# A change to a kernel

A Trainium2 kernel in Tile for eight cores. Each change is traced through the code before it is run; then its result is given, and at the end why.

## The inputs

From the reference program:

~~~python
kernel_name = 'mk_decoder_postln_d1_seqx_r8_867dbf'
~~~

The reference program's inputs, by name, type and shape, before any split over the cores:

~~~text
x: bfloat16 [64, 64, 128]
ctx_1024: bfloat16 [64, 64, 128]
L0_attn_W_in: bfloat16 [512, 128]
L0_attn_conv_w: bfloat16 [256, 1, 3]
L0_attn_conv_b: bfloat16 [256]
L0_attn_W_dt: bfloat16 [256, 256]
L0_attn_A_proj: bfloat16 [256, 256]
L0_attn_B_proj: bfloat16 [256, 256]
L0_attn_C_proj: bfloat16 [256, 256]
L0_attn_W_out: bfloat16 [128, 256]
L0_xattn_ln_m_g: bfloat16 [128]
L0_xattn_ln_m_b: bfloat16 [128]
L0_xattn_ln_l_g: bfloat16 [128]
L0_xattn_ln_l_b: bfloat16 [128]
L0_xattn_Wq: bfloat16 [128, 1024]
L0_xattn_Wkv: bfloat16 [128, 2048]
L0_xattn_Wout: bfloat16 [1024, 128]
L0_ffn_router_w: bfloat16 [32, 128]
L0_ffn_router_bias: bfloat16 [32]
L0_ffn_gate_w: bfloat16 [32, 128, 128]
L0_ffn_up_w: bfloat16 [32, 128, 128]
L0_ffn_down_w: bfloat16 [32, 128, 128]
L0_ffn_sgate_w: bfloat16 [512, 128]
L0_ffn_sup_w: bfloat16 [512, 128]
L0_ffn_sdown_w: bfloat16 [128, 512]
~~~

## The kernel

This version passes the check below.

~~~python
from contextlib import ExitStack
import concourse.bass as bass
from concourse import mybir
from concourse.masks import make_identity
BF = mybir.dt.bfloat16
F32 = mybir.dt.float32
ACT = mybir.ActivationFunctionType
ALU = mybir.AluOpType
AX = mybir.AxisListType
ALL = ("core_a", "core_b", "hbm")
GROUPS = [list(range(8))]
P = 128
E = 32
EPS = 1e-5
def input_shard_spec():
    return {
        "x": (ALL, None, None),
        "ctx_1024": (ALL, None, None),
        "L0_xattn_Wq": (None, ALL),
        "L0_xattn_Wout": (ALL, None),
        "L0_ffn_gate_w": (ALL, None, None),
        "L0_ffn_up_w": (ALL, None, None),
        "L0_ffn_down_w": (ALL, None, None),
    }
def kernel(tc, ins, outs):
    nc = tc.nc
    with ExitStack() as st:
        st.enter_context(nc.allow_low_precision("bf16 pipeline"))
        st.enter_context(tc.manual_schedule(engines={mybir.EngineType.Activation}))
        _body(tc, nc, ins, outs, st)
def _body(tc, nc, ins, outs, st):
    V, S, G, T, SY = nc.vector, nc.scalar, nc.gpsimd, nc.tensor, nc.sync
    pid = SY.partition_id()
    con = st.enter_context(tc.tile_pool(name="con", bufs=1))
    wk = st.enter_context(tc.tile_pool(name="wk", bufs=2))
    psp = st.enter_context(tc.tile_pool(name="psp", bufs=6, space=bass.MemoryType.PSUM))
    psacc = st.enter_context(tc.tile_pool(name="psacc", bufs=2, space=bass.MemoryType.PSUM))
    cnt = [0]
    def C(shape, dt=BF):
        cnt[0] += 1
        return con.tile(shape, dt, name=f"c{cnt[0]}", tag=f"c{cnt[0]}")
    def W(shape, tag, dt=BF, bufs=None):
        cnt[0] += 1
        kw = {} if bufs is None else {"bufs": bufs}
        return wk.tile(shape, dt, name=f"{tag}{cnt[0]}", tag=tag, **kw)
    def PS(shape, dt=F32):
        cnt[0] += 1
        return psp.tile(list(shape), dt, name=f"ps{cnt[0]}", tag="ps")
    x_sb = C([P, 4, P])
    SY.dma_start(out=x_sb[:], in_=ins["x"].rearrange("(t b) s d -> (b s) t d", b=2))
    win_sb = C([P, 4, P])
    S.dma_start(out=win_sb[:], in_=ins["L0_attn_W_in"].rearrange("(c p) i -> p c i", p=P))
    cw_sb = C([P, 2, 3])
    SY.dma_start(out=cw_sb[:], in_=ins["L0_attn_conv_w"].rearrange("(c p) o k -> p c (o k)", p=P))
    cbr = C([1, 2, P])
    G.dma_start(out=cbr[:], in_=ins["L0_attn_conv_b"].rearrange("(o c p) -> o c p", o=1, p=P))
    wdt_sb = C([P, 2, 256])
    S.dma_start(out=wdt_sb[:], in_=ins["L0_attn_W_dt"].rearrange("(c p) i -> p c i", p=P))
    a_sb = C([P, 2, 256])
    SY.dma_start(out=a_sb[:], in_=ins["L0_attn_A_proj"].rearrange("(c p) i -> p c i", p=P))
    b_sb = C([P, 2, 256])
    S.dma_start(out=b_sb[:], in_=ins["L0_attn_B_proj"].rearrange("(c p) i -> p c i", p=P))
    wqkv_sb = C([P, 3, P])
    SY.dma_start(out=wqkv_sb[:, 0, :], in_=ins["L0_xattn_Wq"][:, :])
    SY.dma_start(out=wqkv_sb[:, 1, :], in_=ins["L0_xattn_Wkv"][:, bass.ds(pid * P, P)])
    SY.dma_start(out=wqkv_sb[:, 2, :], in_=ins["L0_xattn_Wkv"][:, bass.ds(pid * P + 1024, P)])
    wout_sb = C([P, P])
    SY.dma_start(out=wout_sb[:], in_=ins["L0_xattn_Wout"][:, :])
    c_sb = C([P, 2, 256])
    SY.dma_start(out=c_sb[:], in_=ins["L0_attn_C_proj"].rearrange("(c p) i -> p c i", p=P))
    wo_sb = C([P, 256])
    SY.dma_start(out=wo_sb[:], in_=ins["L0_attn_W_out"][:, :])
    ctx_sb = C([P, 4, P])
    cx = ins["ctx_1024"].rearrange("(t b) s d -> s t b d", b=2)
    SY.dma_start(out=ctx_sb[0:64, :, :], in_=cx[:, :, 1, :])
    SY.dma_start(out=ctx_sb[64:128, :, :], in_=cx[:, :, 0, :])
    gb_sb = C([P, 4, P])
    for i, n in enumerate(["ln_m_g", "ln_m_b", "ln_l_g", "ln_l_b"]):
        G.dma_start(out=gb_sb[:, i, :], in_=ins["L0_xattn_" + n][:].unsqueeze(0).to_broadcast([P, P]))
    moe_sb = C([P, 12, P])
    for i, n in enumerate(["gate_w", "up_w", "down_w"]):
        SY.dma_start(out=moe_sb[:, 4 * i:4 * i + 4, :], in_=ins["L0_ffn_" + n].rearrange("e h d -> h e d"))
    rw_sb = C([E, P])
    SY.dma_start(out=rw_sb[:], in_=ins["L0_ffn_router_w"][:, :])
    rb_sb = C([P, E])
    G.dma_start(out=rb_sb[:], in_=ins["L0_ffn_router_bias"][:].unsqueeze(0).to_broadcast([P, E]))
    sg_sb = C([P, 4, P])
    SY.dma_start(out=sg_sb[:], in_=ins["L0_ffn_sgate_w"].rearrange("(c p) d -> p c d", p=P))
    su_sb = C([P, 4, P])
    SY.dma_start(out=su_sb[:], in_=ins["L0_ffn_sup_w"].rearrange("(c p) d -> p c d", p=P))
    sd_sb = C([P, 512])
    SY.dma_start(out=sd_sb[:], in_=ins["L0_ffn_sdown_w"][:, :])
    idb = C([P, P])
    make_identity(nc, idb[:])
    onesb = C([P, 256])
    V.memset(onesb[:], 1.0)
    xTp = C([P, 8, 66])
    V.memset(xTp[:], 0.0)
    idf = C([P, P], F32)
    V.tensor_copy(idf[:], idb[:])
    smask = C([P, 8, 65])
    G.memset(smask[:], 1.0)
    G.memset(smask[:, :, 0:1], 0.0)
    dA = [C([P, 8, 64], F32) for _ in range(2)]
    ux = [C([P, 8, 65]) for _ in range(2)]
    for h in range(2):
        G.memset(dA[h][:], 0.0)
        G.memset(ux[h][:], 1.0)
    pbl = C([P, 2])
    G.partition_broadcast(pbl[:], onesb[0:1, 0:2], channels=P)
    cwf = C([P, 2, 3], F32)
    V.tensor_copy(cwf[:], cw_sb[:])
    def transp(out_sb, srcs, eng, np_in=P):
        n = len(srcs)
        ps = PS((P, n, np_in), BF)
        for i, s in enumerate(srcs):
            T.transpose(ps[:, i, :], s, idb[:np_in, :np_in])
        (V.tensor_copy if eng == "v" else S.copy)(out_sb, ps[:])
    S.preload_act_table_set("natural_log_exp_and_others")
    ea_sb = C([P, 2, 256])
    for h in range(2):
        psx = PS((P, 2, P), BF)
        for t in range(2):
            T.transpose(psx[:, t, :], x_sb[:, 2 * h + t, :], idb[:])
        V.tensor_copy(xTp[:, 4 * h:4 * h + 4, 1:65], psx[:].rearrange("p t (b s) -> p (t b) s", b=2))
    wc = C([P, 2, 3, P])
    for c in range(2):
        for k in range(3):
            V.tensor_scalar(wc[:, c, k, :], win_sb[:, c, :], cwf[:, c, k:k + 1], None, ALU.mult)
    winT = C([P, 8, P])
    transp(winT[:, 0:3, :], [wc[:, 0, k, :] for k in range(3)], "v")
    transp(winT[:, 3:6, :], [wc[:, 1, k, :] for k in range(3)], "v")
    S.activation(ea_sb[:], a_sb[:], ACT.Exp)
    transp(winT[:, 6:8, :], [win_sb[:, 2, :], win_sb[:, 3, :]], "s")
    def sq(out_sb, w, eng):
        transp(out_sb, [w[:, dc, rc * P:(rc + 1) * P] for rc in range(2) for dc in range(2)], eng)
    wdtT, aT, bT, woT = C([P, 4, P]), C([P, 4, P]), C([P, 4, P]), C([P, 2, P])
    sq(wdtT[:], wdt_sb, "v")
    sq(aT[:], ea_sb, "s")
    sq(bT[:], b_sb, "s")
    u, z, dl, dBu, xs, ds, zd, y = ([None, None] for _ in range(8))
    def m_silu(h):
        ps = PS((P, 2, 256))
        xx = xTp[:, 4 * h:4 * h + 4, :]
        for c in range(2):
            for k in range(3):
                T.matmul(ps[:, c, :], lhsT=winT[:, 3 * c + k, :], rhs=xx[:, :, k:k + 64], start=(k == 0), stop=False)
            T.matmul(ps[:, c, :], lhsT=cbr[0:1, c, :], rhs=onesb[0:1, :], start=False, stop=True)
        u[h] = C([P, 2, 256])
        S.activation(u[h][:], ps[:], ACT.Silu)
    def m_soft(h):
        ps = PS((P, 2, 256))
        for rc in range(2):
            for dc in range(2):
                T.matmul(ps[:, rc, :], lhsT=wdtT[:, 2 * dc + rc, :], rhs=u[h][:, dc, :], start=(dc == 0), stop=(dc == 1))
        dl[h] = C([P, 2, 256])
        S.activation(dl[h][:], ps[:], ACT.Softplus)
    def m_z(h):
        ps = PS((P, 2, 256))
        for c in range(2):
            T.matmul(ps[:, c, :], lhsT=winT[:, 6 + c, :], rhs=xTp[:, 4 * h:4 * h + 4, 1:65], start=True, stop=True)
        z[h] = C([P, 2, 256])
        S.copy(z[h][:], ps[:])
    def m_ab(h):
        pa, pb = PS((P, 2, 256)), PS((P, 2, 256))
        for w, ps in ((aT, pa), (bT, pb)):
            for dc in range(2):
                for rc in range(2):
                    T.matmul(ps[:, dc, :], lhsT=w[:, 2 * rc + dc, :], rhs=dl[h][:, rc, :], start=(rc == 0), stop=(rc == 1))
        S.activation(dA[h][:, :, 1:64], pa[:].rearrange("p c (b s) -> p (c b) s", s=64)[:, :, 1:64], ACT.Exp, scale=-1.0)
        dBu[h] = W([P, 2, 256], "pr", F32, bufs=4)
        V.tensor_tensor(dBu[h][:], pb[:], u[h][:], ALU.mult)
        xs[h] = C([P, 2, 256])
        V.tensor_tensor_scan(xs[h][:].rearrange("p c f -> p (c f)"), dA[h][:].rearrange("p r s -> p (r s)"),
                             dBu[h][:].rearrange("p c f -> p (c f)"), 0.0, ALU.mult, ALU.add)
        V.tensor_tensor(ux[h][:, :, 1:65], u[h][:].rearrange("p c (b s) -> p (c b) s", s=64),
                        xs[h][:].rearrange("p c (b s) -> p (c b) s", s=64), ALU.mult)
        ds[h] = C([P, 8, 65])
        V.tensor_tensor_scan(ds[h][:].rearrange("p r s -> p (r s)"), smask[:].rearrange("p r s -> p (r s)"),
                             ux[h][:].rearrange("p r s -> p (r s)"), 0.0, ALU.mult, ALU.add)
        zd[h] = C([P, 2, 256])
        V.tensor_tensor(zd[h][:].rearrange("p c (b s) -> p (c b) s", s=64), ds[h][:, :, 1:65],
                        z[h][:].rearrange("p c (b s) -> p (c b) s", s=64), ALU.mult)
    def ln_stats(src, name, extra=False):
        st6 = W([P, 2, 6], "st6", F32)
        mv = W([P, 2, 2], "mv", F32)
        for t in range(2):
            V.bn_stats(st6[:, t, :], src[:, t, :])
        for t in range(2):
            V.bn_aggr(mv[:, t, :], st6[:, t, :])
        n = 2 if extra else 1
        ve = W([P, n, 2], "ve", F32)
        rs = W([P, n, 2], "rs", F32)
        V.tensor_scalar(ve[:, 0, :], mv[:, :, 1], EPS, None, ALU.add)
        if extra:
            V.tensor_scalar(ve[:, 1, :], mv[:, :, 1], 1.0 + EPS, EPS * EPS, ALU.mult, ALU.add)
        S.activation(ve[:], ve[:], ACT.Ln)
        S.activation(rs[:], ve[:], ACT.Exp, scale=-0.5)
        return mv, rs
    KV = [C([P, 2, 2, P]) for _ in range(2)]
    kvT = [C([P, 4, P]) for _ in range(2)]
    x1 = [C([P, 2, P], F32) for _ in range(2)]
    def m_out(h):
        ps = PS((P, 2, 256))
        y[h] = C([P, 2, 256])
        for rc in range(2):
            for dc in range(2):
                T.matmul(ps[:, rc, :], lhsT=c_sb[:, dc, rc * P:(rc + 1) * P], rhs=xs[h][:, dc, :], start=(dc == 0), stop=(dc == 1))
        V.tensor_tensor(y[h][:], ps[:], zd[h][:], ALU.mult)
        po = PS((P, 2, P))
        xx = xTp[:, 4 * h:4 * h + 4, 1:65]
        for t in range(2):
            T.matmul(po[:, t, :], lhsT=xc[h][:, t, :], rhs=idb[:], start=True, stop=False)
            for rc in range(2):
                T.matmul(po[:, t, :], lhsT=y[h][:, rc, t * P:(t + 1) * P], rhs=woT[:, rc, :], start=False, stop=(rc == 1))
        mv, rs = ln_stats(po, f"a{h}", True)
        t1 = W([P, 2, P], "t1", F32)
        for t in range(2):
            V.scalar_tensor_tensor(t1[:, t, :], po[:, t, :], mv[:, t, 0:1], gb_sb[:, 2, :], ALU.subtract, ALU.mult)
        for t in range(2):
            V.scalar_tensor_tensor(KV[h][0:64, t, 0, :], t1[0:64, t, :], rs[0:64, 1, t:t + 1], gb_sb[0:64, 3, :], ALU.mult, ALU.add)
            V.scalar_tensor_tensor(KV[h][64:128, t, 1, :], t1[64:128, t, :], rs[64:128, 1, t:t + 1], gb_sb[64:128, 3, :], ALU.mult, ALU.add)
        for t in range(2):
            V.tensor_scalar(x1[h][:, t, :], po[:, t, :], mv[:, t, 0:1], rs[:, 0, t:t + 1], ALU.subtract, ALU.mult)
        KVb = KV[h][:].rearrange("p t k d -> p (t k) d")
        transp(kvT[h][:], [KVb[:, b, :] for b in range(4)], "v")
    xc = [C([P, 2, P]) for _ in range(2)]
    for h in range(2):
        G.tensor_copy(xc[h][:].rearrange("p t (b s) -> p (t b) s", b=2), xTp[:, 4 * h:4 * h + 4, 1:65])
    for h in range(2):
        m_silu(h)
    qkvT = C([P, 3, P])
    transp(qkvT[:], [wqkv_sb[:, i, :] for i in range(3)], "v")
    mine = C([P, 4, P])
    for h in range(2):
        hs = slice(64 * h, 64 * h + 64)
        ps = PS((P, 2, P))
        T.matmul(ps[:, 0, :], lhsT=qkvT[hs, 0, :], rhs=qkvT[hs, 1, :], start=True, stop=True)
        T.matmul(ps[:, 1, :], lhsT=qkvT[hs, 2, :], rhs=wout_sb[hs, :], start=True, stop=True)
        V.tensor_copy(mine[:, h:4:2, :], ps[:])
    mn = C([P, 8, 4, P])
    emine = C([P, 12, P])
    eall = C([P, 8, 12, P])
    for h in range(2):
        m_soft(h)
    for h in range(2):
        m_z(h)
    S.preload_act_table_set("natural_log_exp_and_others")
    transp(woT[:], [wo_sb[:, 0:P], wo_sb[:, P:2 * P]], "v")
    for h in range(2):
        m_ab(h)
    for i in range(3):
        transp(emine[:, 4 * i:4 * i + 4, :], [moe_sb[:, j, :] for j in range(4 * i, 4 * i + 4)], "s")
    with tc.collective(replica_groups=GROUPS, shared_outs=[mn[:], eall[:]], sems=2) as cc:
        i0 = cc.remote_dma_broadcast_einops(mn[:], mine[:], remote_sem=cc.sems[0], repeat="R p k f -> S p R k f")
        i1 = cc.remote_dma_broadcast_einops(eall[:], emine[:], remote_sem=cc.sems[1], repeat="R p k f -> S p R k f")
        cc.wait_inc(cc.sems[0], i0, acquire=[mn[:]])
        cc.wait_inc(cc.sems[1], i1, acquire=[eall[:]])
    for h in range(2):
        mv, rs = ln_stats(ctx_sb[:, 2 * h:2 * h + 2, :], f"c{h}")
        cn = W([P, 2, P], "cn", F32)
        for t in range(2):
            V.scalar_tensor_tensor(cn[:, t, :], ctx_sb[:, 2 * h + t, :], mv[:, t, 0:1], gb_sb[:, 0, :], ALU.subtract, ALU.mult)
            V.scalar_tensor_tensor(KV[h][0:64, t, 1, :], cn[0:64, t, :], rs[0:64, 0, t:t + 1], gb_sb[0:64, 1, :], ALU.mult, ALU.add)
            V.scalar_tensor_tensor(KV[h][64:128, t, 0, :], cn[64:128, t, :], rs[64:128, 0, t:t + 1], gb_sb[64:128, 1, :], ALU.mult, ALU.add)
    m_out(0)
    qM = [C([P, 16, 256]) for _ in range(2)]
    x2 = [C([P, 2, P], F32) for _ in range(2)]
    pat = [None, None]
    def a_q(h):
        latT = kvT[h][:].rearrange("p (t b) (c j) -> p t (b c) j", b=2, c=2)[:, :, 0:4:3, :]
        for i in range(8):
            ps = PS((P, 2, 256))
            for j in range(2):
                T.matmul(ps[:, j, :], lhsT=mn[:, i, j, :], rhs=latT, start=True, stop=True)
            (V.tensor_copy if i % 2 else S.copy)(qM[h][:, 2 * i:2 * i + 2, :], ps[:])
    def a_core(h, t):
        KVb = KV[h][:].rearrange("p t k d -> p (t k) d")
        pk = W([P, 16, 2, 64], "pk")
        psl = PS((P, 512))
        prs = []
        for bb in range(2):
            b = 2 * t + bb
            pr = W([P, 2, 512], "pr", bufs=4)
            for j in range(2):
                ps = PS((P, 512))
                T.matmul(ps[:], lhsT=kvT[h][:, b, :], rhs=qM[h][:, 8 * j:8 * j + 8, 64 * b:64 * b + 64], start=True, stop=True)
                S.activation(pr[:, j, :], ps[:], ACT.Exp, scale=0.125)
                g = 2 * bb + j
                T.matmul(psl[32 * g:32 * g + 32, :], lhsT=onesb[:, 0:32], rhs=pr[:, j, :], start=True, stop=True, tile_position=(0, 32 * g))
            prs.append(pr)
        Ls = W([P, 512], "Ls", F32)
        Rb = W([P, 512], "Rb")
        S.activation(Ls[:], psl[:], ACT.Ln)
        S.activation(Rb[:], Ls[:], ACT.Exp, scale=-1.0)
        for bb in range(2):
            b = 2 * t + bb
            for j in range(2):
                g = 2 * bb + j
                rbc = W([P, 512], "rbc", bufs=4)
                G.partition_broadcast(rbc[:], Rb[32 * g:32 * g + 1, :], channels=P)
                ps = PS((P, 512))
                T.matmul(ps[:], lhsT=KVb[:, b, :], rhs=prs[bb][:, j, :], start=True, stop=True)
                V.tensor_tensor(pk[:, 8 * j:8 * j + 8, bb, :], ps[:].rearrange("p (h s) -> p h s", s=64),
                                rbc[:].rearrange("p (h s) -> p h s", s=64), ALU.mult)
        if t == 0:
            pat[h] = psacc.tile([P, 2, P], F32, name=f"pat{h}", tag="acc")
        for hd in range(16):
            T.matmul(pat[h][:, t, :], lhsT=pk[:, hd, :, :], rhs=mn[:, hd // 2, 2 + hd % 2, :], start=(hd == 0), stop=(hd == 15))
    def a_ln(h):
        r2 = W([P, 2, P], "r2", F32)
        V.tensor_tensor(r2[:], pat[h][:], x1[h][:], ALU.add)
        mv, rs = ln_stats(r2, f"b{h}")
        for t in range(2):
            V.tensor_scalar(x2[h][:, t, :], r2[:, t, :], mv[:, t, 0:1], rs[:, 0, t:t + 1], ALU.subtract, ALU.mult)
    rwT = C([P, E], F32)
    x2T = [C([P, 256]) for _ in range(2)]
    x2Tf = [C([P, 256], F32) for _ in range(2)]
    wbc = [C([P, E, 256]) for _ in range(2)]
    wd = [nc.dram_tensor(f"wdram{h}", [E, 256], BF) for h in range(2)]
    def router(h):
        ps = PS((P, 2, P))
        for t in range(2):
            T.transpose(ps[:, t, :], x2[h][:, t, :], idf[:])
        V.tensor_copy(x2Tf[h][:], ps[:].rearrange("p t k -> p (t k)"))
        V.tensor_copy(x2T[h][:], ps[:].rearrange("p t k -> p (t k)"))
        psr = PS((P, 2, E))
        for t in range(2):
            T.matmul(psr[:, t, :], lhsT=x2Tf[h][:, t * P:(t + 1) * P], rhs=rwT[:], start=True, stop=True)
        lg = W([P, 2, E], "lg", F32)
        V.tensor_tensor(lg[:], psr[:], rb_sb[:].unsqueeze(1).to_broadcast([P, 2, E]), ALU.add)
        top = W([P, 2, 8], "top", F32)
        for t in range(2):
            V.max(top[:, t, :], lg[:, t, :])
        ex = W([P, 2, E], "ex", F32)
        V.tensor_tensor(ex[:], lg[:], top[:, :, 0:1].to_broadcast([P, 2, E]), ALU.subtract)
        S.activation(ex[:], ex[:], ACT.Exp)
        msk = W([P, 2, E], "msk", F32)
        V.tensor_tensor(msk[:], lg[:], top[:, :, 3:4].to_broadcast([P, 2, E]), ALU.is_ge)
        zs = W([P, 2], "zs", F32)
        V.tensor_reduce(zs[:], ex[:], AX.X, ALU.add)
        em = W([P, 2, E], "em", F32)
        V.tensor_tensor(em[:], ex[:], msk[:], ALU.mult)
        ss = W([P, 2], "ss", F32)
        V.tensor_reduce(ss[:], em[:], AX.X, ALU.add)
        V.scalar_tensor_tensor(ss[:], zs[:], 1e-12, ss[:], ALU.mult, ALU.max)
        V.reciprocal(ss[:], ss[:])
        wgt = W([P, 2, E], "wgt")
        V.tensor_tensor(wgt[:], em[:], ss[:].unsqueeze(2).to_broadcast([P, 2, E]), ALU.mult)
        psw = PS((E, 2, P), BF)
        for t in range(2):
            T.transpose(psw[:, t, :], wgt[:, t, :], idb[:])
        wT = W([E, 256], "wT")
        V.tensor_copy(wT[:], psw[:].rearrange("p t k -> p (t k)"))
        SY.dma_start(out=wd[h][:, :], in_=wT[:])
        for q in range(4):
            SY.dma_start(out=wbc[h][:, 8 * q:8 * q + 8, :], in_=wd[h][8 * q:8 * q + 8, :].unsqueeze(0).to_broadcast([P, 8, 256]))
    sgT, suT, sdT = C([P, 4, P]), C([P, 4, P]), C([P, 4, P])
    acc = [None, None]
    NST = 2 + E // 2
    def step_weights(e):
        if e < 4:
            return sgT[:, e, :], suT[:, e, :], sdT[:, e, :]
        r, k = divmod(e - 4, 4)
        return eall[:, r, k, :], eall[:, r, 4 + k, :], eall[:, r, 8 + k, :]
    def moe_step(h, i):
        if i == 0:
            acc[h] = psacc.tile([P, 2, P], F32, name=f"acc{h}", tag="acc")
            for j in range(2):
                T.matmul(acc[h][:, j, :], lhsT=x2Tf[h][:, j:256:2], rhs=idf[:], start=(j == 0), stop=False, skip_group_check=True)
        ws = [step_weights(2 * i), step_weights(2 * i + 1)]
        pg, pu = PS((P, 2, 256)), PS((P, 2, 256))
        for j in range(2):
            T.matmul(pg[:, j, :], lhsT=ws[j][0], rhs=x2T[h][:], start=True, stop=True)
        for j in range(2):
            T.matmul(pu[:, j, :], lhsT=ws[j][1], rhs=x2T[h][:], start=True, stop=True)
        sg = W([P, 2, 256], "sg", bufs=4)
        S.activation(sg[:], pg[:], ACT.Silu)
        hh = W([P, 2, 256], "hh", bufs=8)
        if i % 2:
            us = W([P, 2, 256], "us", bufs=4)
            S.copy(us[:], pu[:])
            V.tensor_tensor(hh[:], us[:], sg[:], ALU.mult)
        else:
            V.tensor_tensor(hh[:], pu[:], sg[:], ALU.mult)
        hw = hh
        if i >= 2:
            hw = W([P, 2, 256], "hw", bufs=4)
            (G if i % 3 == 0 else V).tensor_tensor(hw[:], hh[:], wbc[h][:, 2 * i - 4:2 * i - 2, :], ALU.mult)
        last = i == NST - 1
        for k in range(2):
            for j in range(2):
                T.matmul(acc[h][:, j, :], lhsT=hw[:, k, j:256:2], rhs=ws[k][2], start=False, stop=(last and k == 1), skip_group_check=True)
    def finish(h):
        mv, rs = ln_stats(acc[h], f"d{h}")
        fin = C([P, 2, P])
        for t in range(2):
            V.tensor_scalar(fin[:, t, :], acc[h][:, t, :], mv[:, t, 0:1], rs[:, 0, t:t + 1], ALU.subtract, ALU.mult)
        fall = W([P, 8, 2, P], "pk")
        with tc.collective(replica_groups=GROUPS, shared_outs=[fall[:]], sems=1) as cc:
            i0 = cc.remote_dma_broadcast_einops(fall[:], fin[:], remote_sem=cc.sems[0], repeat="R p k f -> S p R k f")
            cc.wait_inc(cc.sems[0], i0, acquire=[fall[:]])
        ov = outs[0].rearrange("b s d -> (b s) d").rearrange("(r h p j) d -> h p r (j d)", r=8, h=2, j=2)
        SY.dma_start(out=ov[h], in_=fall[:].rearrange("p r j d -> p r (j d)"))
    a_q(0)
    a_core(0, 0)
    m_out(1)
    a_core(0, 1)
    transp(sgT[:], [sg_sb[:, i, :] for i in range(4)], "v")
    transp(suT[:], [su_sb[:, i, :] for i in range(4)], "v")
    transp(sdT[:], [sd_sb[:, i * P:(i + 1) * P] for i in range(4)], "v")
    transp(rwT[:], [rw_sb[:]], "v", np_in=E)
    a_q(1)
    a_ln(0)
    a_core(1, 0)
    router(0)
    a_core(1, 1)
    for i in range(6):
        moe_step(0, i)
    a_ln(1)
    router(1)
    for i in range(6, NST):
        moe_step(0, i)
    for i in range(4):
        moe_step(1, i)
    finish(0)
    for i in range(4, NST):
        moe_step(1, i)
    finish(1)
~~~

## The check

Each version is built for the chip and then run in the instruction-level simulator with its race detector on. The run must end, and the outputs must be finite and agree with the reference within bounds. A version can fail by a data race, a semaphore race, a deadlock, NaN or inf, wrong values, a read of memory that it has not written, or a refusal by the build. The simulator fills memory that was never written with NaN and refuses most reads of bytes that still belong to an earlier tile. Tile gives a tile its slot at its first write; tiles of one tag take their slots in the order in which the code first writes them, while other ready work may be reordered; a deadlock over slots is found when the kernel is built. The race detector takes semaphore waits and drains, with what follows from them, as order. Queue order serves between TensorE's matmuls and transposes, except in the row-tile case below; on another engine it does not order a compute instruction's write after an earlier compute instruction's read, whatever the distance. It also counts as data races, when nothing orders them, two engines on one PSUM bank and 32-partition quadrant, reads included; two matmuls from different row tiles of one tiling mode into one bank and quadrant; and two Pool instructions in which different Q7 cores both read or both write the same 16 partitions, the cores being counted from each operand's start partition. A wait on an engine's compute instruction covers its earlier compute instructions. Most reads of SBUF or PSUM bytes last written under another tensor's name are refused, padding included.

## Change 1, to the kernel above

~~~diff
--- before.py
+++ after.py
@@ -415,6 +415,13 @@
     a_core(1, 0)
     router(0)
     a_core(1, 1)
+    flg = C([P, 2], mybir.dt.int32)
+    G.memset(flg[:], 0)
+    rv = nc.values_load(flg[0:1, 0:1], engines=(mybir.EngineType.PE, mybir.EngineType.DVE, mybir.EngineType.Activation, mybir.EngineType.Pool), min_val=0, max_val=1)
+    with tc.If(rv != 0):
+        a_q(1)
+        for t in range(2):
+            a_core(1, t)
     for i in range(6):
         moe_step(0, i)
     a_ln(1)
~~~

### Trace

1. There is one hunk, after `a_core(1, 1)`.
 - It adds `flg`, a `con` tile `[P, 2]` int32 of 8 bytes per partition, and a Pool memset of it to 0.
 - It adds `nc.values_load` of `flg[0:1, 0:1]` for PE, DVE, Activation and Pool.
 - It adds a `tc.If(rv != 0)` block that runs `a_q(1)` and `a_core(1, t)` for t = 0, 1.
 - Touched through the block: `qM[1]`, tags `ps`, `pr`, `pk`, `Ls`, `Rb`, `rbc`, `acc`, and the Python variable `pat[1]`.

2. Flag. `G.memset(flg[:], 0)` covers all 8 bytes on 128 partitions, and the load reads partition 0, element 0. Are those bytes written under that name before the load? The memset does so, and Tile tracks the dependency for a tile. The value is 0, so `rv != 0` is false and the body does not run. At build time the body is still traced: Python executes `a_q(1)` and both `a_core` calls once.

3. Engines of the body. `a_q` uses T, V and S. `a_core` uses T, S, V and G (`G.partition_broadcast`). These are the four in the `engines` tuple; no SY instruction is in the body. Whether the builder wants the register on SyncE as well is not shown by the printed lines, and the Trainium skill does not say. No refusal follows from what is printed.

4. Space. `flg` adds 8 bytes, padded to a small unit; the body reuses existing `wk` tags and the same `qM[1]`. The growth is small, so no sum is needed.

5. Slots of tag `acc`, `bufs=2`. First writes in code order were: `pat0`, `pat1`, `acc0`, `acc1`. Now the order is `pat0` (a_core(0,0)), `pat1` (a_core(1,0) before the block), a second `pat1` (in the block, from `if t == 0: pat[h] = psacc.tile(...)`), then `acc0`, `acc1`. Does the third tile wait for ever? `pat0` is last read in `a_ln(0)`, `V.tensor_tensor(r2[:], pat[h][:], x1[h][:], ALU.add)`, which precedes the block, so its slot frees. `acc0` needs the first `pat1`, whose last access is now its own matmul at hd = 15, t = 1; nothing reads it later. `acc1` needs either the second `pat1`, freed after `a_ln(1)`, or `acc0`; `a_ln(1)` precedes `moe_step(1, 0)`. No cycle is found.

6. Other tags in the block: `pk` has two slots, each used and released within its `a_core`; `pr` and `rbc` have four. At t = 0, `pr` takes two tiles, at t = 1 two more, all read by matmuls inside the same call. `ps` has six slots; in `a_core` each is evacuated before more are needed, `psl` being held through four inner tiles. These close on the reads inside the same calls.

7. `qM[1]` after the block: it is a `con` tile already written in full by the unconditional `a_q(1)`, and nothing after the block reads it. Skipping the body leaves it intact.

8. Does `pat[1]` survive a skipped body? The Python rebinding is not conditional: at trace time `pat[1]` becomes the second tile, whatever the runtime value is. Its only writers are the matmuls `T.matmul(pat[h][:, t, :], ... start=(hd == 0), stop=(hd == 15))` inside the block. At hd = 0, 8 and 15, for t = 0 and 1, none executes when the flag is 0. Later `a_ln(1)` reads `pat[1][:]`, that is the second tile, all `[P, 2, P]` fp32 (1024 bytes of one bank).

9. What lies in those bytes? The slot is one that held `pat0` or, if released first, the first `pat1`. Either way the last writes were under another tensor's name. The valid head output for h = 1 sits in the first `pat1`, which nobody reads. The VectorE add in `a_ln(1)` therefore reads bytes never written under the second tile's name, which the simulator refuses. Had the read been allowed, values could be wrong, but the refusal comes first.

10. Would a race come earlier? The block's accesses do not execute, and the slot's earlier users are ordered by Tile's dependencies. The PSUM page of the Trainium skill asks for guarding by bank and quadrant; Tile serializes engines per bank. No earlier fault is shown.

11. Weighing: the stale read at `a_ln(1)` is certain on every schedule, as the flag is the constant 0. A build refusal over the conditional is only possible. The forecast is a refused read of a tile whose only writer was skipped.

Verdict before the run: it reads memory that it has not written, or goes out of bounds (chance of passing: 5 in 100).

### Result

The version read memory that it had not written, or went out of bounds.

~~~text
concourse.bass_interp.WorkerFailure: Worker process crashed during simulation: 1 (exit code 1), 2 (exit code 1), 3 (exit code 1), 4 (exit code 1), 5 (exit code 1), 6 (exit code 1), 7 (exit code 1), 8 (exit code 1)
Worker 1 raised RuntimeError: Attempt to read data for psum tensor pat1_985 (id: 110) accessed memory that's potentially conflicting with
- pat0_548 (line 307, id: 46)
(The other workers' errors are in this exception's `raised`, and on stderr.)
~~~

## Trying a fix

Steps 8 and 9 found this fault. `pat1_985` is the second `pat1`, bound while the arm was traced. `pat0_548` (line 307, id 46) is the earlier tile whose bytes the refused read meets. The arm has to write the existing `pat[1]`, so only the first call may allocate.

~~~diff
--- before.py
+++ after.py
@@ -304,5 +304,5 @@
                 V.tensor_tensor(pk[:, 8 * j:8 * j + 8, bb, :], ps[:].rearrange("p (h s) -> p h s", s=64),
                                 rbc[:].rearrange("p (h s) -> p h s", s=64), ALU.mult)
-        if t == 0:
+        if t == 0 and pat[h] is None:
             pat[h] = psacc.tile([P, 2, P], F32, name=f"pat{h}", tag="acc")
         for hd in range(16):
~~~

`a_ln(1)` now reads the tile that the unconditional `a_core(1, 0)` and `a_core(1, 1)` filled, whichever way the flag goes. In the arm each `start=(hd == 0)` restarts a column half, so a rerun replaces the sums. Tag `acc` returns to four tiles over two slots. The remaining risk is a hidden ordering fault at the join, where `a_ln(1)` depends on matmuls in a skipped arm; that seems small. Chance of passing: 88 in 100.

The patched version passed the check.

The run confirms that the arm can reuse `pat[1]`: the read in `a_ln(1)` passes with the arm skipped. It does not test the arm taken, as `flg` is 0, and the patched version was not run on a chip. The patch cures the fault, adds no wait of its own and gives up no part of the change. The printed arm rebinds no other name that later code reads, so no other place needs mending.

## Why change 1 failed

The rule comes from the message and the stated check: a tile whose writers all sit in a skipped arm has no written bytes, and its slot, where an earlier tile used it, still holds that tile's. Before the change every `a_core` call was unconditional, so the rebinding of `pat[h]` and the matmuls that fill it always went together.

A chip would run the same skipped block (not run): `a_ln(1)` would add what the slot held, the output of `pat0`, to `x1[1]`, giving wrong numbers for half 1.

The trace in hindsight. The forecast was right, by the right cause. Steps 8 and 9 decided it.

Step 9 left the slot open between `pat0` and "the first `pat1`"; the message settles it as `pat0`. Step 5's order of `acc` tiles fits that.

Step 3 left open whether the builder accepts the load for four engines; the simulation started, so the build went through. Step 5's search for a cycle is settled the same way. The patched version passed with the same load and the same arm, which bears out that the tile bound in the arm was the fault.

To carry over. When a call is placed under a runtime `If`, check whether its Python code allocates a tile and rebinds a name that later unconditional code reads; with the arm skipped, that tile has no writer.
